# A change to a kernel

A Trainium2 kernel in Tile for eight cores. Each change is traced through the code before it is run; then its result is given, and at the end why.

## The inputs

From the reference program:

~~~python
kernel_name = 'mk_seq_preln_d1_jaxref_r8_865fb7'
~~~

The reference program's inputs, by name, type and shape, before any split over the cores:

~~~text
L0_attn_hidden_states: bfloat16 [8, 256, 256]
L0_attn_wq: bfloat16 [2048, 256]
L0_attn_wk: bfloat16 [512, 256]
L0_attn_wv: bfloat16 [512, 256]
L0_attn_wo: bfloat16 [256, 2048]
L0_attn_wq_s: bfloat16 [2048, 256]
L0_attn_wk_s: bfloat16 [512, 256]
L0_attn_wv_s: bfloat16 [512, 256]
L0_attn_wo_s: bfloat16 [256, 2048]
L0_ffn_gate_kernel: bfloat16 [256, 8]
L0_ffn_w0_kernel: bfloat16 [8, 256, 512]
L0_ffn_w1_kernel: bfloat16 [8, 256, 512]
L0_ffn_wo_kernel: bfloat16 [8, 512, 256]
~~~

## The kernel

This version passes the check below.

~~~python
import numpy as np
import ml_dtypes
from concourse import bass, mybir
F32 = mybir.dt.float32
BF = mybir.dt.bfloat16
AF = mybir.ActivationFunctionType
ALU = mybir.AluOpType
MESH = ("core_a", "core_b", "hbm")
def input_shard_spec():
    return {"L0_attn_hidden_states": (MESH, None, None)}
def _consts():
    inv = 1.0 / 500000.0 ** (np.arange(0, 64, 2, dtype=np.float64) / 64)
    ang = np.arange(256, dtype=np.float64)[None, :] * inv[:, None]
    cos = np.tile(np.cos(ang), (4, 1))
    sin = np.tile(np.sin(ang), (4, 1))
    return np.concatenate([cos, cos, -sin, sin, np.eye(128)], axis=1).astype(ml_dtypes.bfloat16)
def kernel(tc, ins, outs):
    nc = tc.nc
    x_d = ins["L0_attn_hidden_states"]
    out_d = outs[0]
    cst_d = nc.inline_tensor(_consts(), name="rope_ident")
    groups = [list(range(8))]
    from contextlib import ExitStack
    with ExitStack() as ctx:
        cp = ctx.enter_context(tc.sbuf_pool(name="cp", bufs=1))
        wp = ctx.enter_context(tc.sbuf_pool(name="wp", bufs=1))
        sm = ctx.enter_context(tc.sbuf_pool(name="sm", bufs=2))
        x_sb = cp.tile([128, 2, 256], BF, name="x_sb")
        nc.sync.dma_start(out=x_sb[:], in_=x_d[0].rearrange("(q p) c -> p q c", p=128))
        idt = cp.tile([128, 128], BF, name="idt")
        nc.scalar.dma_start(out=idt[:], in_=cst_d[:, 1024:1152])
        ident = idt[:]
        cst = cp.tile([128, 1024], BF, name="cst")
        coscos = cst[:, 0:512].rearrange("p (a b) -> p a b", a=2)
        sinsin = cst[:, 512:1024].rearrange("p (a b) -> p a b", a=2)
        nc.scalar.preload_act_table(AF.Exp)
        wk_n = wp.tile([128, 4, 256], BF, name="wk_n")
        wq_n = [wp.tile([128, 4, 256], BF, name=f"wq_n{b}") for b in range(2)]
        wq_v = ins["L0_attn_wq"][:, :].rearrange("(n b p) c -> n p b c", p=128, n=4)
        nc.scalar.dma_start(out=wk_n[:], in_=ins["L0_attn_wk"][:, :].rearrange("(b p) c -> p b c", p=128))
        for b in range(2):
            nc.scalar.dma_start(out=wq_n[b][:], in_=wq_v[b])
        nc.scalar.dma_start(out=cst[:], in_=cst_d[:, 0:1024])
        wq_p = wp.tile([128, 2048], BF, name="wq_p")
        wq_g = ins["L0_attn_wq"][1024:2048, :].rearrange("(i jh d) c -> i d jh c", i=4, d=32)
        for i in range(4):
            nc.sync.dma_start(out=wq_p[32 * i:32 * i + 32, :].rearrange("p (a c) -> p a c", c=256), in_=wq_g[i])
        wqT = wp.tile([128, 2, 1024], BF, name="wqT")
        wqT1 = wp.tile([128, 16, 128], BF, name="wqT1")
        wvT = wp.tile([128, 2, 512], BF, name="wvT")
        woT = wp.tile([128, 16, 256], BF, name="woT")
        nc.sync.dma_start_transpose(out=wvT[:], in_=ins["L0_attn_wv"][:, :])
        nc.sync.dma_start_transpose(out=wqT1[:], in_=wq_p[:])
        nc.sync.dma_start_transpose(out=woT[:], in_=ins["L0_attn_wo"][:, :])
        gk = cp.tile([128, 2, 8], BF, name="gk")
        nc.sync.dma_start(out=gk[:], in_=ins["L0_ffn_gate_kernel"][:, :].rearrange("(k p) e -> p k e", p=128))
        w0, w1, wo = [], [], []
        for e in range(8):
            for lst, nm, k in ((w0, "w0", 2), (w1, "w1", 2), (wo, "wo", 4)):
                t = wp.tile([128, k, 1024 // k], BF, name=f"{nm}_{e}")
                nc.sync.dma_start(out=t[:], in_=ins[f"L0_ffn_{nm}_kernel"][e].rearrange("(k p) m -> p k m", p=128))
                lst.append(t)
        nhalf = cp.tile([128, 1], F32, name="nhalf")
        nc.gpsimd.memset(nhalf[:], -0.5)
        v_sb = cp.tile([128, 2, 8, 65], BF, name="v_sb")
        nc.gpsimd.memset(v_sb[:, :, :, 64:65], 1.0)
        def stats(src, q):
            st = sm.tile([128, 6], F32, name="st", tag="st", bufs=4)
            mv = sm.tile([128, 2], F32, name="mv", tag="mv", bufs=4)
            rs = sm.tile([128, 1], F32, name="rs", tag="rs", bufs=4)
            nc.vector.bn_stats(out=st[:], in_=src[:, q, :])
            nc.vector.bn_aggr(out=mv[:], in_=st[:])
            nc.vector.tensor_scalar(out=rs[:], in0=mv[:, 1:2], scalar1=1e-5, scalar2=None, op0=ALU.add)
            nc.gpsimd.tensor_tensor(out=rs[:], in0=rs[:], in1=nhalf[:], op=ALU.pow)
            return mv, rs
        def scale(dst, src, q, mv, rs):
            return nc.vector.tensor_scalar(out=dst[:, q, :], in0=src[:, q, :], scalar1=mv[:, 0:1], scalar2=rs[:, 0:1],
                                           op0=ALU.subtract, op1=ALU.mult)
        xn = cp.tile([128, 2, 256], BF, name="xn")
        for q in range(2):
            xn_ins = scale(xn, x_sb, q, *stats(x_sb, q))
        xnT = cp.tile([128, 2, 256], BF, name="xnT")
        wkT = wp.tile([128, 2, 1024 // 2], BF, name="wkT")
        kR = cp.tile([128, 2, 2, 256], BF, name="kR")
        qR = cp.tile([128, 8, 2, 256], BF, name="qR")
        o_sb = cp.tile([128, 2, 2048], BF, name="o_sb")
        oT = cp.tile([128, 2, 16, 128], BF, name="oT")
        x1 = cp.tile([128, 2, 256], F32, name="x1")
        with tc.psum_pool(name="psA", bufs=2, reuse_waits="tile") as ps, tc.manual_schedule(engines={mybir.EngineType.PE, mybir.EngineType.Pool}):
            def mtile(dt, shape):
                return ps.tile(shape, dt, name="m", tag="m", bufs=4)
            def w_transpose(src):
                m = mtile(BF, [128, 2, 512])
                for cc in range(2):
                    for b in range(4):
                        nc.tensor.transpose(m[:, cc, b * 128:(b + 1) * 128], src[:, b, cc * 128:(cc + 1) * 128], ident)
                return m
            def x_transpose():
                m = mtile(BF, [128, 2, 256])
                for q in range(2):
                    for cc in range(2):
                        nc.tensor.transpose(m[:, cc, q * 128:(q + 1) * 128], xn[:, q, cc * 128:(cc + 1) * 128], ident)
                nc.vector.tensor_copy(out=xnT[:], in_=m[:])
            rope_n = [0]
            def rope(m, dst):
                raw = sm.tile([128, 2, 256], BF, name="raw", tag="raw", bufs=4)
                t1 = sm.tile([128, 2, 256], BF, name="t1", tag="t1", bufs=4)
                t2 = sm.tile([128, 2, 256], BF, name="t2", tag="t2", bufs=4)
                nc.scalar.copy(out=raw[:], in_=m[:])
                nc.vector.tensor_tensor(out=t1[:], in0=raw[:], in1=coscos, op=ALU.mult)
                nc.vector.tensor_tensor(out=t2[:, 0, :], in0=raw[:, 1, :], in1=sinsin[:, 0, :], op=ALU.mult)
                nc.vector.tensor_tensor(out=t2[:, 1, :], in0=raw[:, 0, :], in1=sinsin[:, 1, :], op=ALU.mult)
                rope_n[0] += 1
                eng = nc.gpsimd if rope_n[0] in (6, 9, 10) else nc.vector
                eng.tensor_tensor(out=dst, in0=t1[:], in1=t2[:], op=ALU.add)
            def proj(stat):
                m = mtile(F32, [128, 2, 256])
                for h in range(2):
                    for cc in range(2):
                        nc.tensor.matmul(m[:, h, :], lhsT=stat(h, cc), rhs=xnT[:, cc, :],
                                         start=cc == 0, stop=cc == 1)
                return m
            def wk_block():
                m = w_transpose(wk_n)
                for cc in range(2):
                    for G in range(2):
                        nc.vector.tensor_copy(
                            out=wkT[:, cc, G * 256:(G + 1) * 256].rearrange("p (h i d) -> p i h d", h=2, i=4),
                            in_=m[:, cc, G * 256:(G + 1) * 256].rearrange("p (i h d) -> p i h d", i=4, h=2))
            def wq_block(b):
                m = w_transpose(wq_n[b])
                for cc in range(2):
                    dst = wqT[:, cc, :].rearrange("p (jh i d) -> p i jh d", jh=8, i=4)[:, 2 * b:2 * b + 2]
                    src = m[:, cc, :].rearrange("p (i jh d) -> p i jh d", i=2, jh=8)
                    if cc == 0:
                        nc.scalar.copy(out=dst, in_=src)
                    else:
                        nc.vector.tensor_copy(out=dst, in_=src)
            def q_tile(t):
                def stat(h, cc):
                    if t < 4:
                        c0 = t * 256 + h * 128
                        return wqT[:, cc, c0:c0 + 128]
                    return wqT1[:, (t - 4) * 4 + h * 2 + cc, :]
                rope(proj(stat), qR[:, t])
            def k_tile(G):
                rope(proj(lambda h, cc: wkT[:, cc, G * 256 + h * 128:G * 256 + h * 128 + 128]), kR[:, G])
            def v_proj(kt):
                m = mtile(F32, [128, 512])
                for cc in range(2):
                    nc.tensor.matmul(m[:], lhsT=xnT[:, cc, kt * 128:(kt + 1) * 128], rhs=wvT[:, cc, :],
                                     start=cc == 0, stop=cc == 1)
                nc.scalar.copy(out=v_sb[:, kt, :, 0:64], in_=m[:].rearrange("p (g d) -> p g d", g=8))
            def scores(u):
                G, cols = u
                n = len(cols) * 128
                P = sm.tile([128, 4, 512], BF, name="P", tag="P", bufs=3)
                sp = [ps.tile([128, 2, 512], F32, name="s", tag="s", bufs=2) for _ in range(2)]
                c = 0
                while c < len(cols):
                    t, qt, kt = cols[c]
                    w = 2 if cols[c + 1:c + 2] == [(t, qt + 1, kt)] else 1
                    for h in range(2):
                        for i in range(4):
                            r = slice(32 * i, 32 * i + 32)
                            nc.tensor.matmul(sp[i // 2][:, i % 2, c * 128:(c + w) * 128],
                                             lhsT=kR[r, G, h, kt * 128:(kt + 1) * 128],
                                             rhs=qR[r, t, h, qt * 128:(qt + w) * 128], start=h == 0, stop=h == 1)
                    c += w
                diag = [c for c, (t, qt, kt) in enumerate(cols) if qt == kt]
                step = diag[1] - diag[0]
                for pr in range(2):
                    last_exp[0] = nc.scalar.activation(out=P[:, 2 * pr:2 * pr + 2, 0:n], in_=sp[pr][:, :, 0:n],
                                                       func=AF.Exp, scale=0.125)
                    blk = P[:, 2 * pr:2 * pr + 2, :].rearrange("p i (b q) -> p i b q", q=128)
                    blk = blk[:, :, diag[0]:diag[-1] + 1:step, :]
                    nc.gpsimd.affine_select(out=blk, in_=blk, pattern=[[0, 2], [0, len(diag)], [1, 128]],
                                            compare_op=ALU.is_ge, fill=0.0, base=0, channel_multiplier=-1)
                return u, P
            def attend(uP):
                (G, cols), P = uP
                for t, qt in sorted({(t, qt) for t, qt, kt in cols}):
                    o = mtile(F32, [128, 4, 65])
                    for i in range(4):
                        for kt in range(qt + 1):
                            c = cols.index((t, qt, kt)) * 128
                            nc.tensor.matmul(o[:, i, :], lhsT=P[:, i, c:c + 128], rhs=v_sb[:, kt, 4 * G + i, :],
                                             start=kt == 0, stop=kt == qt)
                    rl = sm.tile([128, 4, 1], F32, name="rl", tag="rl", bufs=4)
                    nc.vector.reciprocal(out=rl[:], in_=o[:, :, 64:65])
                    nc.vector.tensor_tensor(out=o_sb[:, qt, :].rearrange("p (g j d) -> p j g d", g=8, j=4)[:, t % 4, 4 * G:4 * G + 4, :],
                                            in0=o[:, :, 0:64], in1=rl[:].broadcast_to([128, 4, 64]), op=ALU.mult)
            def chunks(G, jp):
                return [(4 * G + i) * 2 + jp for i in range(4)]
            def o_transpose(G, pairs):
                m = mtile(BF, [128, 8, 128])
                for x, (jp, qt) in enumerate(pairs):
                    for k, n in enumerate(chunks(G, jp)):
                        nc.tensor.transpose(m[:, x * 4 + k, :], o_sb[:, qt, n * 128:(n + 1) * 128], ident)
                for x, (jp, qt) in enumerate(pairs):
                    dst = oT[:, qt].rearrange("p (g jp) k -> p jp g k", jp=2)[:, jp, 4 * G:4 * G + 4, :]
                    (nc.scalar.copy if x else nc.vector.tensor_copy)(out=dst, in_=m[:, x * 4:x * 4 + 4])
            def out_proj(G, qts, base):
                m = mtile(F32, [128, len(qts), 256])
                for x, qt in enumerate(qts):
                    for k in range(8):
                        n = chunks(G, k // 4)[k % 4]
                        nc.tensor.matmul(m[:, x, :], lhsT=oT[:, qt, n, :], rhs=woT[:, n, :], start=k == 0, stop=k == 7)
                sl = slice(qts[0], qts[-1] + 1)
                nc.vector.tensor_tensor(out=x1[:, sl, :], in0=m[:], in1=base[:, sl, :], op=ALU.add)
            def pre_moe(q):
                mv, rs = stats(x1, q)
                scale(xh, x1, q, mv, rs)
                scale(xf, x1, q, mv, rs)
                nc.vector.tensor_tensor(out=xl[:, q, :], in0=xf[:, q, :], in1=xh[:, q, :], op=ALU.subtract)
            def x_tr(q):
                for src, dst in ((xh, xhT), (xl, xlT)):
                    m = mtile(BF, [128, 2, 128])
                    for cc in range(2):
                        nc.tensor.transpose(m[:, cc, :], src[:, q, cc * 128:(cc + 1) * 128], ident)
                    nc.vector.tensor_copy(out=dst[:, q], in_=m[:])
            def gate(q):
                m = mtile(F32, [128, 8])
                for n in range(4):
                    nc.tensor.matmul(m[:], lhsT=(xhT, xlT)[n // 2][:, q, n % 2, :], rhs=gk[:, n % 2, :], start=n == 0, stop=n == 3)
                lg = sm.tile([128, 8], F32, name="lg")
                nc.vector.tensor_copy(out=lg[:], in_=m[:])
                top = sm.tile([128, 8], F32, name="top")
                th = sm.tile([128, 2], F32, name="th")
                c1 = sm.tile([128, 8], F32, name="c1")
                nc.vector.max(out=top[:], in_=lg[:])
                nc.vector.tensor_tensor(out=th[:, 0:1], in0=top[:, 0:1], in1=top[:, 1:2], op=ALU.subtract)
                nc.scalar.activation(out=th[:, 0:1], in_=th[:, 0:1], func=AF.Tanh, scale=0.5)
                nc.vector.tensor_scalar(out=th[:, 1:2], in0=th[:, 0:1], scalar1=-0.5, scalar2=0.5, op0=ALU.mult, op1=ALU.add)
                nc.vector.tensor_scalar(out=c1[:], in0=lg[:], scalar1=top[:, 0:1], scalar2=th[:, 0:1],
                                        op0=ALU.is_equal, op1=ALU.mult)
                nc.vector.tensor_scalar(out=comb[:, q, :], in0=lg[:], scalar1=top[:, 1:2], scalar2=th[:, 1:2],
                                        op0=ALU.is_ge, op1=ALU.mult)
                nc.vector.tensor_tensor(out=comb[:, q, :], in0=comb[:, q, :], in1=c1[:], op=ALU.add)
            def up(q, e):
                h = ps.tile([128, 2, 512], F32, name="h", tag="s", bufs=2)
                for n, w_ in enumerate((w0, w1)):
                    for mc in range(4):
                        for cc in range(2):
                            nc.tensor.matmul(h[:, n, mc * 128:(mc + 1) * 128], lhsT=w_[e][:, cc, mc * 128:(mc + 1) * 128],
                                             rhs=xhT[:, q, cc, :], start=cc == 0, stop=cc == 1)
                sl = sm.tile([128, 512], BF, name="sl", tag="sl", bufs=3)
                it = sm.tile([128, 4, 128], BF, name="it", tag="it", bufs=4)
                nc.scalar.activation(out=sl[:], in_=h[:, 0, :], func=AF.Silu)
                nc.vector.tensor_tensor(out=it[:].rearrange("p a b -> p (a b)"), in0=h[:, 1, :], in1=sl[:], op=ALU.mult)
                return q, e, it
            def down(q, e, it):
                y = mtile(F32, [128, 256])
                for k in range(4):
                    nc.tensor.matmul(y[:], lhsT=it[:, k, :], rhs=wo[e][:, k, :], start=k == 0, stop=k == 3)
                nc.vector.scalar_tensor_tensor(out=(ob if e == 7 else x1)[:, q, :], in0=y[:], scalar=comb[:, q, e:e + 1],
                                               in1=x1[:, q, :], op0=ALU.mult, op1=ALU.add)
            def send(cc, q):
                cc.remote_dma_broadcast_einops(every[q][:], ob[:, q, :], remote_sem=cc.sems[q], repeat="R p f -> S p R f")
                cc.wait_inc(cc.sems[q], 16, acquire=[every[q][:]])
                nc.sync.dma_start(out=out_d[:, q * 128:(q + 1) * 128, :].rearrange("r p d -> p r d"), in_=every[q][:])
            last_exp = [None]
            U = [(0, [(t, 0, 0), (t, 1, 0), (t, 1, 1)]) for t in range(4)]
            U.append((1, [(t, 0, 0) for t in range(4, 8)]))
            U += [(1, [(t, 1, kt) for t in (a, a + 1) for kt in range(2)]) for a in (4, 6)]
            xh = cp.tile([128, 2, 256], BF, name="xh")
            xf = cp.tile([128, 2, 256], F32, name="xf")
            xl = cp.tile([128, 2, 256], BF, name="xl")
            xhT = cp.tile([128, 2, 2, 128], BF, name="xhT")
            xlT = cp.tile([128, 2, 2, 128], BF, name="xlT")
            comb = cp.tile([128, 2, 8], F32, name="comb")
            ob = cp.tile([128, 2, 256], BF, name="ob")
            every = [cp.tile([128, 8, 256], BF, name=f"every{q}") for q in range(2)]
            junk = cp.tile([128, 512], BF, name="junk")
            nc.vector.memset(junk[:], 0.0)
            jp = ps.tile([128, 2, 512], F32, name="jp", tag="s", bufs=2)
            for n in range(9):
                nc.tensor.matmul(jp[:, n % 2, :], lhsT=junk[:, 0:128], rhs=junk[:], start=True, stop=True)
            with tc.issue_after(xn_ins.ins):
                wk_block()
            x_transpose()
            wq_block(0)
            wq_block(1)
            k_tile(0)
            q_tile(0)
            q_tile(1)
            v_proj(0)
            v_proj(1)
            p0 = scores(U[0])
            q_tile(2)
            q_tile(3)
            p1 = scores(U[1])
            attend(p0)
            k_tile(1)
            p2 = scores(U[2])
            attend(p1)
            q_tile(4)
            q_tile(5)
            p3 = scores(U[3])
            o_transpose(0, [(0, 0), (0, 1)])
            attend(p2)
            q_tile(6)
            q_tile(7)
            attend(p3)
            p4 = scores(U[4])
            o_transpose(0, [(1, 0), (1, 1)])
            p5 = scores(U[5])
            out_proj(0, [0, 1], x_sb)
            attend(p4)
            p6 = scores(U[6])
            o_transpose(1, [(0, 0), (1, 0)])
            attend(p5)
            out_proj(1, [0], x1)
            pre_moe(0)
            with tc.issue_after(last_exp[0].ins):
                nc.scalar.preload_act_table(AF.Silu)
                attend(p6)
                x_tr(0)
                pend = [up(0, 0)]
                o_transpose(1, [(0, 1), (1, 1)])
                gate(0)
                pend.append(up(0, 1))
                out_proj(1, [1], x1)
                pre_moe(1)
                cc_stack = ExitStack()
                cc = cc_stack.enter_context(tc.collective(replica_groups=groups, shared_outs=[every[0][:], every[1][:]], sems=2))
                for q, e in tuple((0, e) for e in range(2, 8)) + tuple((1, e) for e in range(8)):
                    pend.append(up(q, e))
                    if (q, e) == (0, 6):
                        x_tr(1)
                    if (q, e) == (0, 7):
                        gate(1)
                    down(*pend[0])
                    if pend[0][:2] == (0, 7):
                        send(cc, 0)
                    pend = pend[1:]
                down(*pend[0])
                down(*pend[1])
                send(cc, 1)
                cc_stack.close()
~~~

## The check

Each version is built for the chip and then run in the instruction-level simulator with its race detector on. The run must end, and the outputs must be finite and agree with the reference within bounds. A version can fail by a data race, a semaphore race, a deadlock, NaN or inf, wrong values, a read of memory that it has not written, or a refusal by the build. The simulator fills memory that was never written with NaN and refuses most reads of bytes that still belong to an earlier tile. Tile gives a tile its slot at its first write; tiles of one tag take their slots in the order in which the code first writes them, while other ready work may be reordered; a deadlock over slots is found when the kernel is built.

## Change 1, to the kernel above

~~~diff
--- before.py
+++ after.py
@@ -60,8 +60,6 @@
                 t = wp.tile([128, k, 1024 // k], BF, name=f"{nm}_{e}")
                 nc.sync.dma_start(out=t[:], in_=ins[f"L0_ffn_{nm}_kernel"][e].rearrange("(k p) m -> p k m", p=128))
                 lst.append(t)
-        nhalf = cp.tile([128, 1], F32, name="nhalf")
-        nc.gpsimd.memset(nhalf[:], -0.5)
         v_sb = cp.tile([128, 2, 8, 65], BF, name="v_sb")
         nc.gpsimd.memset(v_sb[:, :, :, 64:65], 1.0)
         def stats(src, q):
@@ -70,8 +68,7 @@
             rs = sm.tile([128, 1], F32, name="rs", tag="rs", bufs=4)
             nc.vector.bn_stats(out=st[:], in_=src[:, q, :])
             nc.vector.bn_aggr(out=mv[:], in_=st[:])
-            nc.vector.tensor_scalar(out=rs[:], in0=mv[:, 1:2], scalar1=1e-5, scalar2=None, op0=ALU.add)
-            nc.gpsimd.tensor_tensor(out=rs[:], in0=rs[:], in1=nhalf[:], op=ALU.pow)
+            nc.gpsimd.tensor_scalar(out=rs[:], in0=mv[:, 1:2], scalar1=1e-5, scalar2=-0.5, op0=ALU.add, op1=ALU.pow)
             return mv, rs
         def scale(dst, src, q, mv, rs):
             return nc.vector.tensor_scalar(out=dst[:, q, :], in0=src[:, q, :], scalar1=mv[:, 0:1], scalar2=rs[:, 0:1],
@@ -108,10 +105,9 @@
                 t2 = sm.tile([128, 2, 256], BF, name="t2", tag="t2", bufs=4)
                 nc.scalar.copy(out=raw[:], in_=m[:])
                 nc.vector.tensor_tensor(out=t1[:], in0=raw[:], in1=coscos, op=ALU.mult)
-                nc.vector.tensor_tensor(out=t2[:, 0, :], in0=raw[:, 1, :], in1=sinsin[:, 0, :], op=ALU.mult)
-                nc.vector.tensor_tensor(out=t2[:, 1, :], in0=raw[:, 0, :], in1=sinsin[:, 1, :], op=ALU.mult)
+                nc.vector.tensor_tensor(out=t2[:], in0=raw[:, ::-1, :], in1=sinsin, op=ALU.mult)
                 rope_n[0] += 1
-                eng = nc.gpsimd if rope_n[0] in (6, 9, 10) else nc.vector
+                eng = nc.gpsimd if rope_n[0] in (5, 6, 7) else nc.vector
                 eng.tensor_tensor(out=dst, in0=t1[:], in1=t2[:], op=ALU.add)
             def proj(stat):
                 m = mtile(F32, [128, 2, 256])
@@ -213,13 +209,14 @@
                 scale(xh, x1, q, mv, rs)
                 scale(xf, x1, q, mv, rs)
                 nc.vector.tensor_tensor(out=xl[:, q, :], in0=xf[:, q, :], in1=xh[:, q, :], op=ALU.subtract)
-            def x_tr(q):
-                for src, dst in ((xh, xhT), (xl, xlT)):
-                    m = mtile(BF, [128, 2, 128])
-                    for cc in range(2):
-                        nc.tensor.transpose(m[:, cc, :], src[:, q, cc * 128:(cc + 1) * 128], ident)
-                    nc.vector.tensor_copy(out=dst[:, q], in_=m[:])
+            def x_tr(q, lo=False):
+                src, dst = (xl, xlT) if lo else (xh, xhT)
+                m = mtile(BF, [128, 2, 128])
+                for cc in range(2):
+                    nc.tensor.transpose(m[:, cc, :], src[:, q, cc * 128:(cc + 1) * 128], ident)
+                nc.vector.tensor_copy(out=dst[:, q], in_=m[:])
             def gate(q):
+                x_tr(q, True)
                 m = mtile(F32, [128, 8])
                 for n in range(4):
                     nc.tensor.matmul(m[:], lhsT=(xhT, xlT)[n // 2][:, q, n % 2, :], rhs=gk[:, n % 2, :], start=n == 0, stop=n == 3)
@@ -292,20 +289,20 @@
             p1 = scores(U[1])
             attend(p0)
             k_tile(1)
+            q_tile(4)
             p2 = scores(U[2])
             attend(p1)
-            q_tile(4)
             q_tile(5)
+            o_transpose(0, [(0, 0), (0, 1)])
             p3 = scores(U[3])
-            o_transpose(0, [(0, 0), (0, 1)])
-            attend(p2)
             q_tile(6)
             q_tile(7)
+            attend(p2)
             attend(p3)
             p4 = scores(U[4])
             o_transpose(0, [(1, 0), (1, 1)])
             p5 = scores(U[5])
-            out_proj(0, [0, 1], x_sb)
+            out_proj(0, [0], x_sb)
             attend(p4)
             p6 = scores(U[6])
             o_transpose(1, [(0, 0), (1, 0)])
@@ -314,12 +311,13 @@
             pre_moe(0)
             with tc.issue_after(last_exp[0].ins):
                 nc.scalar.preload_act_table(AF.Silu)
+                out_proj(0, [1], x_sb)
                 attend(p6)
                 x_tr(0)
                 pend = [up(0, 0)]
                 o_transpose(1, [(0, 1), (1, 1)])
+                pend.append(up(0, 1))
                 gate(0)
-                pend.append(up(0, 1))
                 out_proj(1, [1], x1)
                 pre_moe(1)
                 cc_stack = ExitStack()
~~~

### Trace

1. The diff, hunk by hunk.
 - Hunk 1 removes `nhalf` (SBUF [128,1] F32) and its memset on the Pool queue.
 - Hunk 2, `stats`: the Vector add and Pool `tensor_tensor` pow become one Pool `tensor_scalar`, in0 `mv[:, 1:2]`, immediates 1e-5 and -0.5, output `rs`.
 - Hunk 3, `rope`: two half products become one over `raw[:, ::-1, :]` and `sinsin`, output `t2`; the Pool adds move from calls 6, 9, 10 to 5, 6, 7.
 - Hunk 4: `x_tr` does one of hi or lo; `gate` calls `x_tr(q, True)` first. Tag `m` order changes.
 - Hunk 5: `q_tile(4)` moves before `scores(U[2])`, `o_transpose(0, [(0,0),(0,1)])` before `scores(U[3])` and before `attend(p2)`, `attend(p2)` after `q_tile(7)`; `out_proj(0, [0, 1], x_sb)` becomes `[0]`.
 - Hunk 6: `out_proj(0, [1], x_sb)` enters the `issue_after` block; `gate(0)` moves after `up(0, 1)`.

2. `nhalf`: its only reader was the removed pow line, so no name is left dangling. The later Pool memset of `v_sb[:, :, :, 64:65]` is untouched.

3. `stats`: is the Pool operand legal? `mv[:, 1:2]` and `rs` are SBUF F32 [128,1]; nothing is PSUM. `op0=ALU.add, op1=ALU.pow` computes (var+1e-5)^-0.5, the same value. The pow on Pool was already an ALU op there through `tensor_tensor`; the Trainium skill does not list pow for the scalar form. Writer of `mv` is `bn_aggr` on Vector, and Tile orders that read. `rs` is then read by `scale` on Vector through tracked tiles. Four slots per tag, four `stats` calls in all: no reuse.

4. `raw[:, ::-1, :]`: shape [128,2,256], step on dim 1 of -256 elements starting at element 256. Dim 0 still steps one row. Output half 0 takes raw half 1 times `sinsin[:,0]` (-sin), half 1 takes raw half 0 times +sin: exactly the two removed lines. Could the negative step be refused? An operand is a start address and step/count pairs; the Trainium skill's Vector mode rule speaks of "step ±1", so signed steps exist, and -256 fits 16 bits. The innermost run stays unit step. Whether the slicing helper takes `::-1` is not visible; nothing printed denies it. `sinsin` is itself an AP, as `coscos` was in the line above. All three start at partition 0, so no cross-quadrant question.

5. Rope numbering. Calls: k_tile(0)=1, q0=2, q1=3, q2=4, q3=5, k_tile(1)=6, q4=7, q5=8, q6=9, q7=10. Pool now does q3, k1, q4: inputs `t1`, `t2` and outputs `qR[:,3]`, `kR[:,1]`, `qR[:,4]`, all SBUF. Pool order is fixed by `manual_schedule`. Is there a Pool cycle with `affine_select`? Written order: q3's add precedes p1's selects; k1 and q4 adds precede p2's selects. Each add needs only ACT copy, Vector products and PE projections written earlier. No backward need.

6. Readers of the moved tiles. U[2] is group 0, t=2: needs q2 and `kR[:,0]`. U[3] needs q3. U[4], t 4..7 with `kR[:,1]`, follows q7. All written before.

7. `o_transpose(0, [(0,0),(0,1)])` needs care: which `o_sb` columns does it read, and are they written before p2's attend? `chunks(0, 0)` gives n=(i)*2+0 = 0,2,4,6. The columns are n*128 to n*128+127. `attend` writes `o_sb[:, qt]` viewed as (g j d) with j = t % 4, d=64, g = 0..3: column g*256 + j*64. For t=0: g*256+0..63; t=1: g*256+64..127. Chunk n=2g covers g*256..g*256+127, thus j=0 and 1 only. Those are p0 and p1, both attended before: `attend(p1)` comes after `scores(U[2])` and before q5. Suspicion closed. The second `o_transpose(0, [(1,0),(1,1)])`, chunks 2g+1, needs j=2,3: `attend(p2)` and `attend(p3)` precede it.

8. Tag `P`, bufs=3, with `attend(p2)` now later. P tiles: p0 to p6. p3's first write (ACT exp) takes p0's slot; p0 is attended before. p4 takes p1's slot, attended. p5 takes p2's, attended before p4. p6 takes p3's, attended before p4. Live at most p2 and p3. No cycle.

9. PSUM: tag `m` 4 slots of 2 KiB = 4 banks; tag `s` 2 slots of 4 KiB = 4 banks; total 8, unchanged. `out_proj(0,[0])` makes [128,1,256] F32, 1 KiB; max is unchanged. Each `m` tile is released by Vector or ACT. PE order is the written one, and an `m` first write waits until one of the tag's four slots is free. For `o_transpose` before `scores(U[3])`: it needs attend(p1)'s normalisation, with no need of p3. Evacuation with `x=1` uses ACT copy; ACT is not manually ordered and it depends on earlier PE only.

10. x1 ordering. `out_proj(0,[0],x_sb)` writes `x1[:,0:1]`; then `out_proj(1,[0],x1)` reads and writes it; `pre_moe(0)` reads half 0. Good. Half 1: `out_proj(0,[1],x_sb)` now runs after `pre_moe(0)` and before `out_proj(1,[1],x1)`, which reads it. Does anything read `x1[:,1]` between? `pre_moe(0)` uses `x1[:,0]` only. `down` for q=1 is much later. `oT[:,1]` for group 0 is written by both o_transposes for (0,1) and (1,1), all earlier; the second o_transpose for group 1 writes chunks 8 to 15, so no overlap with the chunks read.

11. `issue_after(last_exp[0].ins)` adds edges only to instructions on the activation's engine. `last_exp[0]` is p6's second exp. The PE matmuls of the moved `out_proj` are not held. It ends on a Vector add. No cycle.

12. `x_tr`/`gate`. `x_tr(0)` writes `xhT[:,0]`, which `up(0,0)` and `up(0,1)` read. `gate(0)` first does `x_tr(0, True)`, writing `xlT[:,0]`, then matmuls read xhT, xlT. `xl` came from `pre_moe(0)`. In the loop, `x_tr(1)` at (0,6), `gate(1)` at (0,7), before `up(1,0)`. `comb[:,0]` is written by `gate(0)`; first `down` is in the loop. `comb[:,1]` precedes `down(1,0)`.
 Does `gate`'s nested `m` cause a slot cycle? The lo tile is evacuated by Vector before the gate tile; each is used in order.

13. `up(0,1)` before `gate(0)`: tag `s`, h tiles. `up(0,0)` and `up(0,1)` take two slots freed by p6's exps and `up(0,0)`'s predecessors; `sl` 3, `it` 4 slots. pend holds at most three; unchanged. The Tanh in `gate(0)` now follows the Silu of up(0,1) or not; table loads are inserted as needed and either order gives the same values.

14. Weighing. Collective code and sends are unchanged; `ob`, `every` unaffected. Numerics stay the same up to rounding; `rs` before was stored as F32 between ops, the fused one keeps F32. The riskiest new access is the early `o_transpose`, closed by `[:, t % 4, 4 * G:4 * G + 4, :]` putting only t=0 and 1 in its chunks; next the reversed view and the Pool immediate pow, where the printed code shows nothing against them. The forecast is a pass, with a small remainder for a build refusal of those operands.

Verdict before the run: it passes the check (chance of passing: 87 in 100).

### Result

The version was refused by the build.

~~~text
AssertionError: tensor_scalar on nc.gpsimd: op0=add and op1=pow must each be one of bypass, add, subtract, mult, max, min, is_equal, is_gt, is_ge, is_le, is_lt, the Pool engine's TENSOR_SCALAR op set (neuron-cc: NCC_IXCG966 "Instruction engine check failed (Pool)"; a bit-vector op pair is a Vector-engine-only form there, NCC_IBIR766). not_equal and the bit-vector ops run on nc.vector.tensor_scalar; divide, pow, mod and abs_max on neither engine's tensor_scalar
~~~

## Trying a fix

The message says that `tensor_scalar` on `nc.gpsimd` may take `op0` and `op1` only from the Pool engine's set, and that `pow` is on neither engine's `tensor_scalar`. The line at fault is the new one in `stats`, with `op0=ALU.add, op1=ALU.pow`; `add` is in the list and `pow` is not. Step 3 of the trace left this open and inferred legality from the old Pool `tensor_tensor` pow, which is a different instruction. The build stops at the first `stats` call. A repair has to raise var+1e-5 to -0.5 in a form that the build takes. Moving the same operation to `nc.vector` would meet the same refusal. The parent's `tensor_tensor` pow passed, and it needs a tensor exponent, so `nhalf` and its memset have to return with it. The add goes back to Vector as it was. No other printed `tensor_scalar` uses `pow`.

~~~diff
--- before.py
+++ after.py
@@ -61,4 +61,6 @@
                 nc.sync.dma_start(out=t[:], in_=ins[f"L0_ffn_{nm}_kernel"][e].rearrange("(k p) m -> p k m", p=128))
                 lst.append(t)
+        nhalf = cp.tile([128, 1], F32, name="nhalf")
+        nc.gpsimd.memset(nhalf[:], -0.5)
         v_sb = cp.tile([128, 2, 8, 65], BF, name="v_sb")
         nc.gpsimd.memset(v_sb[:, :, :, 64:65], 1.0)
@@ -69,5 +71,6 @@
             nc.vector.bn_stats(out=st[:], in_=src[:, q, :])
             nc.vector.bn_aggr(out=mv[:], in_=st[:])
-            nc.gpsimd.tensor_scalar(out=rs[:], in0=mv[:, 1:2], scalar1=1e-5, scalar2=-0.5, op0=ALU.add, op1=ALU.pow)
+            nc.vector.tensor_scalar(out=rs[:], in0=mv[:, 1:2], scalar1=1e-5, scalar2=None, op0=ALU.add)
+            nc.gpsimd.tensor_tensor(out=rs[:], in0=rs[:], in1=nhalf[:], op=ALU.pow)
             return mv, rs
         def scale(dst, src, q, mv, rs):
~~~

The restored lines are those of the version that passed, so the refusal in `stats` goes away, and `nhalf` costs 32 bytes per partition as before. The remaining risk is what the early refusal hid: the view `raw[:, ::-1, :]` may be refused, and the moved `attend`, `out_proj` and `gate` calls have not yet been built under the manual schedule. The traced orders of tags `m`, `s` and `P` show no cycle, so a pass is likely. Chance of passing: 82 in 100.

The patched version passed the check.

The pass confirms that the refused pair of ops was the only fault the check finds in this version; the patched version was not run on a chip. The patch cures the fault. It gives up all that the change did in `stats`: the fused op, and the removal of `nhalf` and its memset. The `rope`, reordering and `gate` hunks stay, though no run tested any of them alone. By the message, the add alone could also stand on Pool's `tensor_scalar`.

## Why change 1 failed

The rule that decides the case is printed only in the build's message: an ALU op is allowed per instruction form and per engine, so an op that Pool takes in `tensor_tensor` may be refused in its `tensor_scalar`. Operand shapes, memories and ordering play no part. Before the change the lines were protected by their split: Vector's `tensor_scalar` did only the add, and the power had a form of its own with a tensor exponent.

On a chip. The build refuses this version, so no program exists and nothing reaches a chip.

The trace in hindsight. Step 3 went wrong. It wrote that the pow "was already an ALU op there through `tensor_tensor`" and took this as support for the new line, although it noted that it had no source for pow in the scalar form. That an op is legal in one instruction form of an engine does not show that it is legal in another. The printed code gave a hint: the passing kernel spent a constant tile, a memset and a separate Vector add to use pow on Pool, which is odd if `scalar2=-0.5` were accepted.

Step 14 ranked the early `o_transpose` as the riskiest access and put the Pool immediate pow behind it, although step 7 had closed the first and nothing had closed the second.

The patched version keeps the reversed `raw` view, the reordered tiles, the split `out_proj` and the new `gate`. Its pass agrees with the conclusions of steps 4 to 13 on them, and no second fault showed.

To carry over. When a change moves an ALU op from one instruction form to another, as from `tensor_tensor` to `tensor_scalar`, or between engines, check the op against the set allowed for that instruction on that engine; here pow is accepted on Pool as `tensor_tensor` but on neither engine's `tensor_scalar`.
